# A change to a kernel

A Trainium2 kernel in raw Bass. Each change is traced through the code before it is run; then its result is given, and at the end why.

## The inputs

From the reference program:

~~~python
kernel_name = 'mk_gnn_preln_d4_gnn_r8_c592e9'
~~~

The reference program's inputs, by name, type and shape:

~~~text
x: float32 [2500, 256]
src: int32 [80000]
dst: int32 [80000]
edge_attr_256: float32 [80000, 256]
edge_type_8: int32 [80000]
L0_gnn_W_l: float32 [256, 256]
L0_gnn_W_r: float32 [256, 256]
L0_gnn_b_r: float32 [256]
L1_gnn_W1: float32 [256, 512]
L1_gnn_b1: float32 [512]
L1_gnn_bn_gamma: float32 [512]
L1_gnn_bn_beta: float32 [512]
L1_gnn_W2: float32 [512, 256]
L1_gnn_b2: float32 [256]
L1_gnn_ln_w: float32 [256]
L1_gnn_ln_b: float32 [256]
L1_gnn_gn_w: float32 [256]
L1_gnn_gn_b: float32 [256]
L1_gnn_gn_ms: float32 [256]
L2_gnn_weight: float32 [8, 256, 256]
L2_gnn_bias: float32 [256]
L3_gnn_W: float32 [256, 256]
L3_gnn_a_src: float32 [8, 32]
L3_gnn_a_dst: float32 [8, 32]
L3_gnn_gamma: float32 [256]
L3_gnn_beta: float32 [256]
~~~

## The kernel

This version passes the check below. Parts that the changes do not touch are left out, as marked.

~~~python
from contextlib import ExitStack
import concourse.bass as bass
from concourse import mybir
F32 = mybir.dt.float32
I32 = mybir.dt.int32
F16 = mybir.dt.float16
ALU = mybir.AluOpType
ACT = mybir.ActivationFunctionType
AX = mybir.AxisListType
def gnn_kernel(nc, a, out):
    N, D = a["x"].shape
    E = a["src"].shape[0]
    NW, WN = 20, 125
    GT, TE = 5, 128
    GE = GT * TE
    NG = E // GE
    RING = 5
    CHUNK = 5
    NCH = NG // CHUNK
# ... lines 20 to 33 left out
    with ExitStack() as ctx:
        def sb(name, shape, dt=F32):
            return ctx.enter_context(nc.sbuf_tensor(name, shape, dt))
        def sem(name):
            return ctx.enter_context(nc.semaphore(name))
        h_table = [nc.dram_tensor(f"h_table{l}", (N, D), F32, kind="Internal").ap() for l in range(2)]
        xt_table = nc.dram_tensor("xt_table", (R * N, D), F32, kind="Internal").ap()
        start_table = nc.dram_tensor("start_table", (NG + CHUNK, GE + 1), F32, kind="Internal").ap()
        dst_table = nc.dram_tensor("dst_table", (NG + CHUNK, GE), F32, kind="Internal").ap()
        edge_table = nc.dram_tensor("edge_table", (NG, 3), F32, kind="Internal").ap()
        part_table = nc.dram_tensor("part_table", (NG + CHUNK, 2 * DH), F32, kind="Internal").ap()
        max_table = nc.dram_tensor("max_table", (CH, 2 * NCH), F32, kind="Internal").ap()
        hh_table = nc.dram_tensor("hh_table", (N, DH), F32, kind="Internal").ap()
        x = sb("x", [WN, NW, D])
        h = sb("h", [WN, NW, D])
        acc = sb("acc", [WN, NW, DH])
        stats = sb("stats", [WN, NW, 6])
        mean_var = sb("mean_var", [WN, NW, 2])
        rstd = sb("rstd", [WN, NW])
        shift = sb("shift", [WN, NW])
        stage = sb("stage", [128, 2 * CHUNK * GT * DH])
        rows_att = stage[:].rearrange("p (r j c) -> p r j c", r=2 * CHUNK, j=GT)
        rows = stage[:, 0:RING * GT * DH].rearrange("p (r j c) -> p r j c", r=RING, j=GT)
        attr = stage[:, RING * GT * DH:RING * GT * (DH + D)].rearrange("p (r j c) -> p r j c", r=RING, j=GT)
        src_idx = sb("src_idx", [128, NG + 2 * CHUNK, GT], I32)
        rel_idx = sb("rel_idx", [128, NG + RING, GT], I32)
# ... lines 60 to 65 stand in the diff
        ones = sb("ones", [128, 128])
        hT = sb("hT", [128, KD, N])
        scratch = hT[:].rearrange("p k n -> p (k n)")
        onehot_t = scratch[0:WN, 0:GE]
        penalty = scratch[0:WN, GE:2 * GE]
        msg = scratch[:, 2 * GE:2 * GE + GT * DH].rearrange("p (j c) -> p j c", j=GT)
        diag = scratch[:, 2 * GE + GT * DH:2 * GE + GT * DH + H * TE].rearrange("p (h e) -> p h e", h=H)
        dst_rows = scratch[0:WN, 0:CHUNK * GE].rearrange("p (b e) -> p b e", b=CHUNK)
        node_sel = scratch[0:WN, CHUNK * GE:(CHUNK + 2) * GE].rearrange("p (b e) -> p b e", b=2)
        all_nodes = scratch[0:NG, 0:N]
        pieces = stage[0:NG, 0:2 * DH].rearrange("p (t c) -> p t c", t=2)
        piece_sel = stage[0:NG, CHUNK * GT * DH:CHUNK * GT * DH + 2 * N].rearrange("p (t n) -> p t n", t=2)
        dst_k = sb("dst_k", [128, NG, GT])
        tile_max = sb("tile_max", [WN, GT, H])
        node_ref = sb("node_ref", [WN, 2 * H])
        score = sb("score", [128, GT, H])
        s_dst = sb("s_dst", [WN, NW, H])
        s_dst_wide = sb("s_dst_wide", [WN, 2, 2 * CH - H])
        s_src_c = sb("s_src_c", [128, GT, CHUNK, H])
        neg_node = sb("neg_node", [WN, NW])
        piece_max = sb("piece_max", [CH, NCH, 2])
        edges_row = sb("edges_row", [H, NG, 3])
        edge_pen = sb("edge_pen", [H, 2 * NG + 1])
        unsorted = sb("unsorted", [1, 4])
        unsorted_i = sb("unsorted_i", [1, 1], I32)
# ... lines 91 to 133 left out
        raw = stage[0:NG, 0:3 * GE].bitcast(I32).rearrange("p (a e) -> p a e", a=3)
# ... lines 135 to 146 left out
        before = sb("before", [128, 128])
# ... lines 148 to 171 left out
        s_rows = [[sem(f"rows_gathered{l}_{b}") for b in range(RING)] for l in range(3)]
# ... lines 173 to 183 left out
        s_seen = sem("exponents_seen")
# ... lines 185 to 191 left out
        s_first, s_more, s_split, s_part = sem("group_summed_first"), sem("window_summed_more"), sem("pieces_split"), [sem(f"piece_written{b}") for b in range(CHUNK)]
# ... lines 193 to 201 left out
        s_share, s_prefix, s_digits, s_digits_t, s_moves = (sem(n) for n in ("shares_ready", "shares_summed", "digits_ready", "digits_turned", "moves_ready"))
        s_turn, s_turned, s_perm, s_posi = sem("turns_ready"), sem("edges_turned"), sem("permuted_out"), sem("positions_ready")
        s_begun = sem("gathers_begun")
        s_elu, s_elud, s_out = sem("elu_arg"), sem("elu_done"), sem("out_written")
        def row_bc(v, n):
            return v.rearrange("(a d) -> a d", a=1).broadcast_to([n, v.shape[0]])
        def pairs(eng, step):
            for b in range(2):
                step(0, b, True)
            with eng.Fori(1, NW // 2) as i:
                for b in range(2):
                    step(i, b, False)
        def rings(eng, step):
            with eng.Fori(0, NG // RING) as i:
                for b in range(RING):
                    step(i, b)
        def decoded(eng, word):
            why = "the list holds windows of nodes"
            first = nc.s_assert_within(eng.snap(word & 31), 0, NW - 1, skip_runtime_bounds_check_because=why)
            end = nc.s_assert_within(eng.snap((word >> 5) & 31), 1, NW, skip_runtime_bounds_check_because=why)
            return first, end
        def word_of(eng, g, by=0):
            return eng.value_load(spans[0:1, by, bass.ds(g, 1)], min_val=0, max_val=32 * NW + NW - 1)
        def window_word(eng, g, by=0):
            return decoded(eng, word_of(eng, g, by))
# ... lines 227 to 242 stand in the diff
            first_visit(first)
            with eng.If(eng.snap(end - first) > 1):
                second = nc.s_assert_within(eng.snap(first + 1), 1, NW - 1, skip_runtime_bounds_check_because=why)
                with eng.Fori(second, end) as w:
                    further_visit(w)
        def each_window(eng, g, first_visit, further_visit, by=0):
            visits_of(eng, window_word(eng, g, by), first_visit, further_visit)
        def chunks(eng, step):
            with eng.Fori(0, NCH // 2) as i:
                for p in range(2):
                    step(2 * i + p, i, p, False)
            step(NCH - 1, NCH // 2, 0, True)
        def by_order(eng, when_unsorted, when_sorted):
            eng.wait_ge(s_order, 1)
            is_unsorted = eng.value_load(unsorted_i[0:1, 0:1], min_val=0, max_val=1)
            with eng.If(is_unsorted > 0):
                when_unsorted()
            with eng.Else():
                when_sorted()
        def ring_before(b):
            return (b - 1) % RING
        class Visits:
            def __init__(self, eng, steps=1):
                self.most = steps * NG * NW + 1
                self.eng, self.reg = eng, eng.alloc_register(f"visits_{nc.next_id()}")
                eng.reg_mov(self.reg, 0)
            def next(self):
                self.eng.reg_add(self.reg, self.reg, 1)
                return self.now()
            def now(self):
                return self.eng.snap(self.reg, min_val=1, max_val=self.most)
# ... lines 274 to 277 left out
        def _(sp):
# ... lines 279 to 304 left out
            with nc.allow_non_contiguous_dma("three numbers a group"):
# ... lines 306 to 316 left out
            with sp.Fori(0, NG // RING - 1) as i:
# ... lines 318 to 342 left out
        def _(pool):
# ... lines 344 to 347 left out
            nc.gpsimd.memset(spans[:, :, NG:], 0)
            nc.gpsimd.memset(zeros[:], 0.0)
            nc.gpsimd.iota(place_of_group[:], [[GE - 1, 2]], base=0, channel_multiplier=GE, allow_small_or_imprecise_dtypes=True)
            nc.gpsimd.memset(before[:], 1.0)
# ... lines 352 to 361 left out
            nc.gpsimd.affine_select(out=before[:], in_=before[:], compare_op=ALU.is_gt, fill=0.0, base=0,
# ... lines 363 to 370 left out
            def gathers(l, table, width, written):
                for s, n in written:
                    pool.wait_ge(s, n)
                def step(i, b):
                    pool.wait_ge(s_slot[l], RING * i + b + 1)
                    pool.sem_inc(s_begun, 1)
                    for j in range(GT):
                        pool.indirect_dma_start(rows[:, b, j, 0:width], None, table,
                                                bass.IndirectOffsetOnAxis(ap=slot[:, b, j:j + 1], axis=0)
                                                ).then_inc(s_rows[l][b], 16)
                rings(pool, step)
# ... lines 382 to 395 left out
            def gather_att(c, i, p, tail):
                for b in range(CHUNK):
                    pool.wait_ge(s_slot[3], CHUNK * c + b + 1)
                    pool.sem_inc(s_begun, 1)
# ... lines 400 to 403 left out
            chunks(pool, gather_att)
        @block.scalar
        def _(act):
            def normed(l):
# ... lines 408 to 410 left out
                with act.Fori(0, NW) as w:
                    nc.scalar.activation(window(h, w), window(x, w), ACT.Relu,
                                         bias=shift[:, bass.ds(w, 1)], scale=rstd[:, bass.ds(w, 1)]).then_inc(s_h[l], 1)
            def turned(l, blocks):
                def step(i, b, first):
                    act.wait_ge(s_nt, NT_BASE[l] + 2 * i + b + 1)
                    if not first:
                        act.wait_ge(s_mm, MM_BASE[l] + MM_STEPS[l] * (2 * i + b - 1))
                    nc.scalar.activation(nodesT_b[:, b, 0:blocks * WN], bank[b][:, 0:blocks * WN], ACT.Copy
                                         ).then_inc(s_ntc, 1)
                pairs(act, step)
# ... lines 422 to 434 left out
            with act.Fori(0, NC) as c:
# ... lines 436 to 445 left out
            with act.Fori(0, NC) as c:
# ... lines 447 to 467 left out
            def attention_unsorted():
                visits = Visits(act)
                def visit(w):
                    v = visits.next()
# ... lines 472 to 478 left out
                with act.Fori(0, NG) as g:
                    each_window(act, g, visit, visit)
            def attention_sorted():
                visits = Visits(act)
# ... lines 483 to 487 left out
                                      start_table[bass.ds(CHUNK * c + b, 1), :].broadcast_to([H, GE + 1])).then_inc(s_pen3, 16)
                def select(b, word, loads):
                    act.wait_ge(s_drow[b], 16 * loads)
                    def visit(ahead):
                        def body(w):
                            v = visits.next()
                            act.wait_ge(s_sdst, act.snap(v + 1) if ahead else v)
                            nc.scalar.activation(s_dst_wide[:, b % 2, CH - H:CH], window(s_dst, w), ACT.Copy)
                            nc.scalar.activation(node_sel[:, b % 2, :], dst_rows[:, b, :], ACT.Abs, bias=neg_node[:, bass.ds(w, 1)])
                            act.drain()
                            nc.scalar.activation(node_sel[:, b % 2, :], node_sel[:, b % 2, :], ACT.Relu,
                                                 bias=ones[0:WN, 0:1], scale=-1.0).then_inc(s_sel, 1)
                        return body
                    visits_of(act, word, visit(b == 0), visit(True))
                def store_piece(c, b):
                    act.dma_start(part_table[bass.ds(CHUNK * c + CHUNK + b, 1), :].rearrange("a (t c) -> (a t) c", t=2),
                                  split[WN:WF, b, :]).then_inc(s_part[b], 16)
                def scores(c, i, p):
                    act.wait_ge(s_half[p], 16 * GT * CHUNK * (i + 1))
                    nc.scalar.activation(s_src_c[:], rows_att[:, CHUNK * p:CHUNK * p + CHUNK, :, D:DH].rearrange("p b j h -> p j b h"),
                                         ACT.Copy).then_inc(s_srcc, 1)
                    words.load(c + 1, 1 - p)
                    act.wait_ge(s_argc, c + 1)
                    nc.scalar.activation(run, top, ACT.Exp).then_inc(s_expc, 1)
                    load_penalties(c + 1)
                words = Words(act)
                act.wait_ge(s_ev, EV_BASE[3] + NW)
                for b in range(CHUNK - 2):
                    act.sem_inc(s_part[b], 16)
                for b in range(CHUNK):
                    load_dst(b, b)
                load_penalties(0)
                words.load(0, 0)
                for b in range(CHUNK):
                    select(b, words.of(0, b), 1)
                    act.wait_ge(s_sel, visits.now())
                    load_dst(CHUNK + b, b)
                scores(0, 0, 0)
                def step(c, i, p, tail):
                    act.wait_ge(s_wt, c + 1)
                    nc.scalar.activation(rows_att[:, CHUNK * p:CHUNK * p + CHUNK, :, D:DH].rearrange("p b j h -> p j b h"),
                                         weight_at[p], ACT.Copy).then_inc(s_wc, 1)
                    if not tail:
                        for b in range(CHUNK):
                            select(b, words.of(1 - p, b), c + 2)
                            act.wait_ge(s_sel, visits.now())
                            load_dst(CHUNK * c + 2 * CHUNK + b, b)
                        scores(c + 1, i + p, 1 - p)
                    act.wait_ge(s_split, CHUNK * c + CHUNK - 2)
                    act.sem_inc(s_seen, 1)
                    for b in (CHUNK - 2, CHUNK - 1):
                        store_piece(c - 1, b)
                    for b in range(CHUNK - 2):
                        store_piece(c, b)
                chunks(act, step)
                act.wait_ge(s_pen3, 16 * CHUNK * (NCH + 1))
                act.wait_ge(s_split, NG)
                for b in (CHUNK - 2, CHUNK - 1):
                    store_piece(NCH - 1, b)
                act.dma_start(max_table, piece_max[:].rearrange("p c t -> p (c t)")).then_inc(s_max_t, 16)
                for b in range(CHUNK):
                    act.wait_ge(s_part[b], 16 * (NCH + 1))
                act.dma_start(pieces.rearrange("p t c -> p (t c)"), part_table[CHUNK:CHUNK + NG, :]).then_inc(s_piece, 16)
                act.wait_ge(s_max_t, 16)
                with nc.allow_non_contiguous_dma("pairs of maxima"):
                    for b in range(CHUNK):
                        act.dma_start(level2.rearrange("p (c b t) -> p c b t", b=CHUNK, t=2)[:, :, b, :],
                                      max_table[H * b:H * b + H, :].rearrange("p (c t) -> p c t", t=2)).then_inc(s_max_r, 16)
                act.wait_ge(s_arg2, 1)
                nc.scalar.activation(run2, top2, ACT.Exp).then_inc(s_exp2, 1)
            by_order(act, attention_unsorted, attention_sorted)
            act.wait_ge(s_var, 5)
            nc.scalar.activation(rstd[:], rstd[:], ACT.Sqrt).then_inc(s_std, 1)
            act.wait_ge(s_elu, 1)
            nc.scalar.activation(acc[:, :, 0:D], acc[:, :, 0:D], ACT.Exp).then_inc(s_elud, 1)
        @block.tensor
        def _(pe):
            pe.wait_ge(s_const, 1)
            pe.wait_ge(s_flt, 2)
            for i, part in enumerate((flt[:, 0, :], flt[:, 1, :], flt[:, 3, :])):
                for j in range(GT):
                    q = i * GT + j
                    last = nc.tensor.transpose(bank[q // 4][:, 128 * (q % 4):128 * (q % 4) + NG],
                                               part[:, TE * j:TE * j + TE], ident[0:NG, 0:NG])
            last.then_inc(s_lists_t, 1)
            nc.tensor.transpose(bank[4][0:1, 0:NG], span_f[:, 2:3], ident[0:NG, 0:NG]).then_inc(s_lists_t, 1)
            pe.wait_ge(s_share, 1)
            nc.tensor.matmul(bank[5][0:NG, 0:NW], before[0:NG, 0:NG], share[:], start=True, stop=True)
            nc.tensor.matmul(bank[5][:, NW:2 * NW], ones[0:NG, :], share[:], start=True, stop=True).then_inc(s_prefix, 1)
            def turn(l, blocks):
                def step(i, b, first):
                    pe.wait_ge(s_nb, NB_BASE[l] + 2 * i + b + 1)
                    if not first:
                        pe.wait_ge(s_ntc, NTC_BASE[l] + 2 * i + b - 1)
                    for k in range(blocks):
                        last = nc.tensor.transpose(bank[b][:, WN * k:WN * k + WN], nodes_b[:, b, 128 * k:128 * k + 128],
                                                   ident[0:WN, 0:WN])
                    last.then_inc(s_nt, 1)
                return step
            def two_steps(first_step, second_step):
# ... lines 588 to 591 left out
                with pe.Fori(1, NW // 2) as i:
# ... lines 593 to 596 left out
            def sums(l, width, ready, after=lambda i, b: None):
                visits = Visits(pe)
                nc.tensor.matmul(bank[6][0:WN, 0:width], ident[:, 0:WN], zeros[:, 0:width], start=True, stop=True).then_inc(s_sum[l], 1)
                def step(i, b):
                    def visit(w):
                        pe.wait_ge(s_onehot[l], visits.next())
                        for j in range(GT):
                            last = nc.tensor.matmul(bank[6 + b % 2][0:WN, 0:width], onehot[b % 2][:, j, 0:WN], rows[:, b, j, 0:width],
                                                    start=(j == 0), stop=(j == GT - 1))
                        last.then_inc(s_sum[l], 1)
                    ready(i, b)
                    each_window(pe, RING * i + b, visit, visit, by=int(l == 2))
                    after(i, b)
                rings(pe, step)
# ... lines 611 to 659 left out
            with pe.Fori(1, NC) as c:
# ... lines 661 to 671 left out
            with pe.Fori(1, NC) as c:
# ... lines 673 to 710 left out
            def attention_unsorted():
                visits, tiles = Visits(pe), Visits(pe, GT)
                def group(b, p):
                    def visit(w):
                        v = visits.next()
                        pe.wait_ge(s_onehot[3], v)
                        for j in range(GT):
                            last = nc.tensor.transpose(bank[j // 4][0:WN, TE * (j % 4):TE * (j % 4) + TE], onehot[0][:, j, 0:WN], ident[:])
                        last.then_inc(s_oht, 1)
                        for j in range(GT):
                            pe.wait_ge(s_diag, tiles.next())
                            for q in range(2):
                                last = nc.tensor.matmul(bank[2 + q][0:WN, :], onehot[0][:, j, 0:WN],
                                                        diag[:, 4 * q:4 * q + 4, :].rearrange("p h e -> p (h e)"), start=True, stop=True)
                            last.then_inc(s_spread, 1)
                        pe.wait_ge(s_ohtc, v)
                        pe.wait_ge(s_ref, v)
                        for j in range(GT):
                            last = nc.tensor.matmul(bank[4][:, 2 * H * j:2 * H * j + 2 * H], onehot_t[:, TE * j:TE * j + TE],
                                                    node_ref[:], start=True, stop=True)
                        last.then_inc(s_back, 1)
                        pe.wait_ge(s_msg, v)
                        for j in range(GT):
                            last = nc.tensor.matmul(bank[6][0:WN, 0:DH], onehot[0][:, j, 0:WN], msg[:, j, :], start=(j == 0),
                                                    stop=(j == GT - 1))
                        last.then_inc(s_sum[3], 1)
                    return visit
                with pe.Fori(0, NG) as g:
                    each_window(pe, g, group(0, 0), group(0, 0))
            def attention_sorted():
                visits, spreads = Visits(pe), Visits(pe)
                def spread_s_dst(b, word):
# ... lines 743 to 751 left out
                    visits_of(pe, word, visit(b == 0), visit(False))
                def sum_group(c, p, b):
                    q = (CHUNK * p + b) % 2
                    def visit(done):
                        def body(w):
                            pe.wait_ge(s_onehot[3], visits.next())
# ... lines 758 to 763 left out
                    visits_of(pe, words.of(p, b), visit(s_first), visit(s_more))
# ... lines 765 to 770 left out
                words = Words(pe)
                words.load(0, 0)
                pe.sem_inc(s_sdst, 2)
                pe.sem_inc(s_more, 1)
                for b in range(CHUNK):
                    spread_s_dst(b, words.of(0, b))
                add_s_src(0)
                def step(c, i, p, tail):
                    words.load(c + 1, 1 - p)
                    pe.wait_ge(s_expc, c + 1)
                    pe.sem_inc(s_seen, 1)
                    for j in range(GT):
                        last = nc.tensor.transpose(weight_bank[p][:, CH * j:CH * j + CH], run[:, TE * j:TE * j + TE], ident[0:CH, 0:CH])
                    last.then_inc(s_wt, 1)
                    pe.wait_ge(s_lrelu, c + 1)
                    for b, spread in enumerate(((0, 1), (2, 3), (4,), (), ())):
                        sum_group(c, p, b)
                        if not tail:
                            for k in spread:
                                spread_s_dst(k, words.of(1 - p, k))
                            if 4 in spread:
                                add_s_src(c + 1)
                chunks(pe, step)
# ... lines 794 to 807 left out
        def _(dve):
# ... lines 809 to 830 left out
                dve.drain()
                V.tensor_reduce(rank[:, 0:2], cmp[:], AX.X, ALU.add)
                dve.drain()
                V.tensor_scalar(rank[:, 2:3], rank[:, 1:2], 1.0, 32.0, ALU.add, ALU.mult)
                dve.drain()
                V.tensor_tensor(span_f[:, 2:3], rank[:, 2:3], rank[:, 0:1], ALU.add)
                dve.drain()
            span(bounds[0:NG, 1:NW])
            V.tensor_copy(edges_of[:, 0:2], span_f[:, 0:2])
            V.tensor_copy(edges_of[:, 2:3], rank[:, 6:7])
            dve.drain()
            node = flt[:, 0, :]
            for t in range(2):
                V.tensor_scalar(above, node, edges_of[:, t:t + 1], None, ALU.is_equal)
                dve.drain()
                V.scalar_tensor_tensor(inside, node, (BIG, -BIG)[t], above, ALU.subtract, ALU.mult)
                dve.drain()
                V.tensor_tensor((order, flt[:, 3, :])[t], node, inside, ALU.subtract)
                dve.drain()
                node = order
            V.tensor_copy(span_f[:, 2:3], span_f[:, 2:3]).then_inc(s_flt, 1)
            dve.wait_ge(s_lists_t, 1)
            for i, t in enumerate((dst_f, src_idx, dst_k)):
                for j in range(GT):
                    q = i * GT + j
# ... lines 856 to 861 stand in the diff
            V.tensor_reduce(unsorted[:, 0:1], seq[0:1, 2, :], AX.X, ALU.max)
            dve.drain()
            V.tensor_reduce(unsorted[:, 1:2], edge_pen[0:1, 0:NG - 1], AX.X, ALU.max)
            dve.drain()
            V.tensor_tensor(unsorted_i[:], unsorted[:, 0:1], unsorted[:, 1:2], ALU.max).then_inc(s_order, 1)
            dve.drain()
            V.memset(edge_pen[:], -BIG)
            dve.drain()
            between = edge_pen[:, 0:2 * NG].rearrange("p (g t) -> p t g", t=2)
            V.tensor_tensor(between[:, 1, :], seq[:, 0, :], seq[:, 1, :], ALU.not_equal)
            V.tensor_tensor(between[:, 0, 1:NG], seq[:, 1, 0:NG - 1], seq[:, 0, 1:NG], ALU.not_equal)
            dve.drain()
            V.tensor_scalar(edge_pen[:, 1:2 * NG], edge_pen[:, 1:2 * NG], -BIG, None, ALU.mult)
            def statistics(w, of):
                V.bn_stats(stats[:, bass.ds(w, 1), :].rearrange("p w s -> p (w s)"), of)
            def norm(l):
                dve.drain()
                for w in range(NW):
                    V.bn_aggr(mean_var[:, w, :], stats[:, w, :])
                dve.drain()
                V.tensor_scalar_add(rstd[:], mean_var[:, :, 1], EPS).then_inc(s_var, 1)
                dve.wait_ge(s_std, l + 1)
                V.reciprocal(rstd[:], rstd[:])
                dve.drain()
                V.scalar_tensor_tensor(shift[:], mean_var[:, :, 0], -1.0, rstd[:], ALU.mult, ALU.mult).then_inc(s_rstd, 1)
# ... lines 887 to 900 left out
            def window_register():
                reg = dve.alloc_register(f"window_{nc.next_id()}")
                dve.reg_mov(reg, 0)
                return reg
            def held(reg):
                return nc.s_assert_within(dve.snap(reg), 0, NW - 1, skip_runtime_bounds_check_because="it holds a window of nodes")
            def hold(reg, w):
                dve.reg_add(reg, dve.snap(w), 0)
            def sums(l, width, idx, before, after=lambda i, b: None):
                for b in range(RING - 1):
                    fill_slot(idx, b, b, l)
                visits, pending = Visits(dve), window_register()
# ... lines 913 to 915 left out
                def add_pending(b):
                    w = held(pending)
                    dve.drain()
                    dve.wait_ge(s_sum[l], visits.now())
                    V.tensor_tensor(acc[:, bass.ds(w, 1), 0:width].rearrange("p w d -> p (w d)"),
                                    acc[:, bass.ds(w, 1), 0:width].rearrange("p w d -> p (w d)"),
                                    bank[6 + b % 2][0:WN, 0:width], ALU.add)
                def step(i, b):
                    g = RING * i + b
                    last = ring_before(b)
                    before(i, b)
                    def first_visit(w):
                        visits.next()
                        if last % 2 != b % 2:
                            onehots(g, w, l, b % 2, nodes)
                            add_pending(last)
                        else:
                            add_pending(last)
                            onehots(g, w, l, b % 2, nodes)
                        hold(pending, w)
                        fill_slot(idx, g + RING - 1, last, l)
                    def further_visit(w):
                        visits.next()
                        add_pending(b)
                        onehots(g, w, l, b % 2, nodes)
                        hold(pending, w)
                    each_window(dve, g, first_visit, further_visit, by=int(l == 2))
                    after(i, b)
                rings(dve, step)
                visits.next()
                add_pending(RING - 1)
            dve.wait_ge(s_x, 16)
            with dve.Fori(0, NW) as w:
# ... lines 949 to 952 left out
            with dve.Fori(1, NW) as w:
# ... lines 954 to 987 left out
            ints = lambda t: t.bitcast(I32)
# ... lines 989 to 1033 left out
            def staged_and_taken(stage_, take):
# ... lines 1035 to 1038 left out
                with dve.Fori(1, NW // 2) as i:
# ... lines 1040 to 1073 left out
            with dve.Fori(0, NC) as c:
# ... lines 1075 to 1090 left out
            with dve.Fori(0, NC) as c:
# ... lines 1092 to 1153 left out
            def stage_h(l):
                def step(i, b, first):
                    dve.wait_ge(s_h[l], 2 * i + b + 1)
                    if not first:
                        dve.wait_ge(s_nt, NT_BASE[l] + 2 * i + b - 1)
                    V.tensor_copy(nodes_b[:, b, 0:D], window(h, 2 * i + b)).then_inc(s_nb, 1)
                return step
# ... lines 1161 to 1188 left out
            V.tensor_copy(spans[0:1, 1, 0:NG], bank[6][0:1, 0:NG]).then_inc(s_lists, 1)
# ... lines 1190 to 1197 left out
            with dve.Fori(0, NW) as w:
# ... lines 1199 to 1221 left out
            def attention_unsorted():
                visits, tiles = Visits(dve), Visits(dve, GT)
                V.memset(run_max[:], -BIG)
                dve.drain()
                def group(c, p, i):
                    def run_group(b):
                        g = CHUNK * c + b
                        rows_b = rows_att[:, bass.ds(b + CHUNK * p, 1), :, :].rearrange("p r j c -> p (r j) c")
                        def visit(w):
                            v = visits.next()
# ... lines 1232 to 1266 left out
                            V.scalar_tensor_tensor(score[:], score[:], SLOPE, score[:], ALU.mult, ALU.max)
                            dve.drain()
                            V.tensor_tensor(score[:], score[:], back[:, :, H:2 * H], ALU.subtract)
                            dve.drain()
                            V.tensor_scalar_min(score[:], score[:], 0.0).then_inc(s_arg, 1)
                            dve.wait_ge(s_exp, v)
                            V.tensor_copy(msg[:, :, D:DH], weight[:])
                            V.tensor_tensor(msg[:, :, 0:D].rearrange("p j (h d) -> p j h d", h=H),
                                            rows_b[:, :, 0:D].rearrange("p j (h d) -> p j h d", h=H),
                                            weight[:].rearrange("p j (h e) -> p j h e", e=1).broadcast_to([128, GT, H, HD]), ALU.mult
                                            ).then_inc(s_msg, 1)
                            dve.wait_ge(s_dexp, v)
                            V.tensor_tensor(heads(mine[:, 0:D]), heads(mine[:, 0:D]),
                                            decay[:].rearrange("p (h d) -> p h d", d=1).broadcast_to([WN, H, HD]), ALU.mult)
                            V.tensor_tensor(mine[:, D:DH], mine[:, D:DH], decay[:], ALU.mult)
                            dve.drain()
                            dve.wait_ge(s_sum[3], v)
                            V.tensor_tensor(mine, mine, bank[6][0:WN, 0:DH], ALU.add)
                            dve.drain()
                        each_window(dve, g, visit, visit)
                        V.tensor_copy(slot[:, bass.ds(b + CHUNK * p, 1), :].rearrange("p g j -> p (g j)"),
                                      src_idx[:, bass.ds(g + 2 * CHUNK, 1), :].rearrange("p g j -> p (g j)")).then_inc(s_slot[3], 1)
                    return run_group
                def step(c, i, p, tail):
                    with dve.Fori(0, CHUNK) as b:
# ... lines 1292 to 1302 stand in the diff
                    dve.wait_ge(s_first, done)
                    dve.wait_ge(s_more, seen)
                    mine = acc[:, bass.ds(w, 1), :].rearrange("p w d -> p (w d)")
                    V.tensor_tensor(mine, mine, bank[5 + q][0:WN, 0:DH], ALU.add)
                    dve.wait_ge(s_part[b], stored)
                    last = V.tensor_copy(split[96:WF, b, :], bank[5 + q][96:WF, 0:DH])
                    if closing:
                        last.then_inc(s_split, 1)
                        fill_slot(src_idx, CHUNK * c + b + 2 * CHUNK, CHUNK * p + b, 3)
                def backwards(t):
                    return t[:, ::-1]
                def maxima(penalties, level_, run_, top_):
                    n = level_.shape[1]
                    V.tensor_tensor_scan(run_, penalties[:, 0:n], level_, -BIG, ALU.add, ALU.max)
                    dve.drain()
                    V.tensor_tensor_scan(backwards(top_), backwards(penalties[:, 1:n + 1]), backwards(run_), -BIG, ALU.add, ALU.max)
                    dve.drain()
                def scores(c):
                    dve.wait_ge(s_pre, c + 1)
                    V.tensor_scalar(level, pre, SLOPE, None, ALU.mult)
                    dve.drain()
                    V.tensor_tensor(level, pre, level, ALU.max).then_inc(s_lrelu, 1)
                    dve.drain()
                    dve.wait_ge(s_pen3, 16 * CHUNK * (c + 1))
                    maxima(pen_att, level, run, top)
                    V.tensor_copy(piece_max[:, bass.ds(c, 1), :].rearrange("p c t -> p (c t)"), top[:, ::GE - 1])
                    dve.drain()
                    V.tensor_tensor(top, level, top, ALU.subtract).then_inc(s_argc, 1)
                words = Words(dve)
                words.load(0, 0)
                scores(0)
                def group(c, p, b, before):
                    q = (CHUNK * p + b) % 2
                    def first_visit(w):
                        onehots_att(CHUNK * c + b, w, q, dst_k, WF)
                        if b == 0:
                            dve.wait_ge(s_wc, c + 1)
                        mine = rows_att[:, CHUNK * p + b, :, 0:D].rearrange("p j (h d) -> p j h d", h=H)
                        V.tensor_tensor(mine, mine,
                                        weight_at[p][:, :, b, :].rearrange("p j (h e) -> p j h e", e=1).broadcast_to([128, GT, H, HD]),
# ... lines 1343 to 1371 stand in the diff
                V.tensor_tensor(node_of(all_nodes), bounds[0:NG, 0:NW].rearrange("p (w n) -> p w n", n=1).broadcast_to([NG, NW, WN]),
                                lanes[0:NG, 0:WN].rearrange("p (w n) -> p w n", w=1).broadcast_to([NG, NW, WN]), ALU.add)
                dve.drain()
                for t in range(2):
                    V.tensor_scalar(piece_sel[:, t, :], all_nodes, edges_of[:, t:t + 1], None, ALU.is_equal)
                dve.wait_ge(s_max_r, 16 * CHUNK)
                maxima(edge_pen, level2, run2, top2)
                V.tensor_tensor(top2, level2, top2, ALU.subtract).then_inc(s_arg2, 1)
                dve.wait_ge(s_piece, 16)
                dve.wait_ge(s_w2, 1)
                share_of = second.rearrange("p t (h e) -> p t h e", e=1)
                for t in range(2):
                    V.tensor_tensor(heads(pieces[:, t, 0:D]), heads(pieces[:, t, 0:D]), share_of[:, t, :, :].broadcast_to([NG, H, HD]), ALU.mult)
                V.tensor_tensor(pieces[:, :, D:DH], pieces[:, :, D:DH], second, ALU.mult).then_inc(s_scaled, 1)
                def join(i, b, first):
                    w = 2 * i + b
                    dve.wait_ge(s_join, w + 1)
                    mine = acc[:, bass.ds(w, 1), :].rearrange("p w d -> p (w d)")
                    V.tensor_tensor(mine, mine, bank[5 + b][0:WN, 0:DH], ALU.add).then_inc(s_joined, 1)
                pairs(dve, join)
                dve.drain()
            by_order(dve, attention_unsorted, attention_sorted)
            V.tensor_scalar_max(s_dst[:], acc[:, :, D:DH], 1e-30)
            dve.drain()
            V.reciprocal(s_dst[:], s_dst[:])
# ... lines 1397 to 1403 left out
            with dve.Fori(0, NW) as w:
# ... lines 1405 to 1407 left out
            with dve.Fori(0, NW) as w:
# ... lines 1409 to 1441 left out
~~~

## The check

Each version is built for the chip and then run in the instruction-level simulator with its race detector on. The run must end, and the outputs must be finite and agree with the reference within bounds. A version can fail by a data race, a semaphore race, a deadlock, NaN or inf, wrong values, a read of memory that it has not written, or a refusal by the build. The simulator fills memory that was never written with NaN and refuses most reads of bytes that still belong to an earlier tile.

## Change 1, to the kernel above

~~~diff
--- before.py
+++ after.py
@@ -60,6 +60,8 @@
         dst_f = sb("dst_f", [128, NG, GT])
         slot = sb("slot", [128, 2 * CHUNK, GT], I32)
         spans = sb("spans", [1, 2, NG + CHUNK], I32)
+        chunk_spans = sb("chunk_spans", [1, NCH + 1, 2], I32)
+        shifted = sb("shifted", [1, NCH + 1, CHUNK], I32)
         src_f = sb("src_f", [128, NG, GT])
         lanes = sb("lanes", [128, WF])
         ident = sb("ident", [128, 128])
@@ -227,16 +229,17 @@
         class Words:
             def __init__(self, eng):
                 self.eng = eng
-                self.regs = [[eng.alloc_register(f"word_{nc.next_id()}") for _ in range(CHUNK)] for _ in range(2)]
+                self.regs = [[eng.alloc_register(f"word_{nc.next_id()}") for _ in range(2)] for _ in range(2)]
                 for half in self.regs:
                     for reg in half:
                         eng.reg_mov(reg, 0)
             def load(self, c, p):
-                for b in range(CHUNK):
-                    word = word_of(self.eng, CHUNK * c + b)
-                    self.eng.reg_add(self.regs[p][b], self.eng.snap(word), 0)
+                for k in range(2):
+                    word = self.eng.value_load(chunk_spans[0:1, bass.ds(c, 1), k], min_val=0, max_val=2 ** 30 - 1)
+                    self.eng.reg_add(self.regs[p][k], self.eng.snap(word), 0)
             def of(self, p, b):
-                return decoded(self.eng, self.eng.snap(self.regs[p][b], min_val=0, max_val=32 * NW + NW - 1))
+                word = self.eng.snap(self.regs[p][b // 3], min_val=0, max_val=2 ** 30 - 1)
+                return decoded(self.eng, self.eng.snap(word >> (10 * (b % 3))) if b % 3 else word)
         def visits_of(eng, first_end, first_visit, further_visit):
             first, end = first_end
             why = "the list holds windows of nodes"
@@ -856,6 +859,15 @@
                     V.tensor_copy(t[:, 0:NG, j], bank[q // 4][:, 128 * (q % 4):128 * (q % 4) + NG])
             dve.wait_ge(s_lists_t, 2)
             V.tensor_copy(spans[0:1, 0, 0:NG], bank[4][0:1, 0:NG]).then_inc(s_lists, 1)
+            dve.drain()
+            by_chunk = spans[0:1, 0, :].rearrange("p (c b) -> p c b", b=CHUNK)
+            for b in range(CHUNK):
+                V.tensor_single_scalar(shifted[:, :, b], by_chunk[:, :, b], 10 * (b % 3), ALU.logical_shift_left)
+            dve.drain()
+            for k in range(2):
+                V.tensor_tensor(chunk_spans[:, :, k], shifted[:, :, 3 * k], shifted[:, :, 3 * k + 1], ALU.bitwise_or)
+            dve.drain()
+            V.tensor_tensor(chunk_spans[:, :, 0], chunk_spans[:, :, 0], shifted[:, :, 2], ALU.bitwise_or)
             dve.wait_ge(s_edge_row, 16)
             seq = edges_row[:].rearrange("p g t -> p t g")
             V.tensor_tensor(edge_pen[0:1, 0:NG - 1], seq[0:1, 1, 0:NG - 1], seq[0:1, 0, 1:NG], ALU.is_gt)
@@ -1292,11 +1304,11 @@
                         group(c, p, i)(b)
                 chunks(dve, step)
             def attention_sorted():
-                visits, more, pending = Visits(dve), Visits(dve), window_register()
+                visits, more, pending = Visits(dve), Visits(dve), [window_register() for _ in range(2)]
                 more.next()
                 def add_pending(c, b, p, closing):
                     q = (CHUNK * p + b) % 2
-                    w = held(pending)
+                    w = held(pending[q])
                     seen = more.now()
                     done, stored = dve.snap(CHUNK * c + b + 1), dve.snap(16 * (c + 1))
                     dve.drain()
@@ -1343,29 +1355,22 @@
                                         ALU.mult).then_inc(s_msgc, 1)
                         if before:
                             add_pending(*before, True)
-                        hold(pending, w)
+                        hold(pending[q], w)
                     def further_visit(w):
                         add_pending(c, b, p, False)
                         more.next()
                         onehots_att(CHUNK * c + b, w, q, dst_k, WF)
-                        hold(pending, w)
+                        hold(pending[q], w)
                     visits_of(dve, words.of(p, b), first_visit, further_visit)
-                def step(c, i, p, before, tail):
+                def step(c, i, p, tail):
                     for b in range(CHUNK):
-                        group(c, p, b, before)
-                        before = (c, b, p)
-                        if b == 2 and not tail:
-                            add_pending(*before, True)
-                            before = None
-                            words.load(c + 1, 1 - p)
-                            scores(c + 1)
-                step(0, 0, 0, None, False)
-                with dve.Fori(0, NCH // 2 - 1) as i:
-                    step(2 * i + 1, i, 1, (2 * i, CHUNK - 1, 0), False)
-                    step(2 * i + 2, i, 0, (2 * i + 1, CHUNK - 1, 1), False)
-                step(NCH - 2, NCH // 2 - 1, 1, (NCH - 3, CHUNK - 1, 0), False)
-                step(NCH - 1, NCH // 2, 0, (NCH - 2, CHUNK - 1, 1), True)
-                add_pending(NCH - 1, CHUNK - 1, 0, True)
+                        group(c, p, b, (c, b - 1, p) if 0 < b < CHUNK - 1 else None)
+                    if not tail:
+                        words.load(c + 1, 1 - p)
+                        scores(c + 1)
+                    add_pending(c, CHUNK - 2, p, True)
+                    add_pending(c, CHUNK - 1, p, True)
+                chunks(dve, step)
                 node_of = lambda t: t.rearrange("p (w n) -> p w n", w=NW)
                 for b in range(CHUNK):
                     dve.wait_ge(s_drow[b], 16 * (NCH + 1))
~~~

### Trace

**Step 1. The diff, hunk by hunk.**
- Hunk 1: two int32 SBUF tensors on partition 0, `chunk_spans` [1, NCH+1, 2] and `shifted` [1, NCH+1, CHUNK].
- Hunk 2: `Words` keeps 2 registers per half instead of 5, loads from `chunk_spans`, and `of` shifts by `10 * (b % 3)`.
- Hunk 3: DVE builds `shifted` and `chunk_spans` from `spans[0:1, 0, :]`, after the copy that increments `s_lists`.
- Hunk 4: `pending` becomes two registers, indexed by q.
- Hunk 5: the DVE group loop is rewritten. `scores(c + 1)` moves from after group 2 to after group 4, and groups 3 and 4 close after it. The peeled steps become `chunks(dve, step)`.

**Step 2. Space and shapes.** The new tensors take 28 bytes per chunk on a partition, which is small. `(c b)` over NG+CHUNK gives NCH+1 rows of 5, matching both tensors. The largest index is `words.load(c + 1, ...)` on PE in the tail, c+1 = NCH, inside NCH+1 rows.

**Step 3. Does the packing lose bits?** A word is at most 32·20+19 = 659, below 1024. Three words at shifts 0, 10, 20 stay below 2^30, matching `max_val=2 ** 30 - 1`. Registers: b=0,1,2 go to `b // 3` = 0 and b=3,4 to 1. The ORs put shifted 0|1|2 into k=0 and 3|4 into k=1. `decoded` masks with 31 after `>> 5`, so neighbours above bit 10 are discarded. Shifts and ORs are exact on the 32-bit lane, as the Trainium skill's page on DVE scalar operands and raw-bit mode states. The operands are VectorE int32 in SBUF, which is legal.

**Step 4. Are the bytes written before they are read?** On DVE there is a drain after the `spans` copy, one after the shifts, and one between the two rounds of OR. The pad `spans[:, :, NG:]` comes from `nc.gpsimd.memset(spans[:, :, NG:], 0)`, early on Pool. DVE has waited `s_lists_t` 2, and PE waited `s_const` 1 before that. The increment of `s_const` is in left-out lines, so that one link cannot be closed from print. Readers of `chunk_spans` sit inside `by_order`, behind `act.wait_ge`-style `eng.wait_ge(s_order, 1)`. That increment follows `V.tensor_reduce(unsorted...)` and two printed drains, so the last OR is complete. This is ordered for ACT, PE and DVE itself.

**Step 5. Two pending registers: do banks and windows match?** q = (5p+b)%2. For p=0 it runs 0,1,0,1,0; for p=1 it runs 1,0,1,0,1. Group 3 and group 4 therefore hold different registers and different banks `bank[5 + q]`. Group 4 uses the bank of group 2, which was read by `add_pending(c, 2, p, True)` in group 3's first visit. The next chunk's group 0 uses group 3's bank, read at the end of the chunk before. No bank or onehot buffer is reused too early.

**Step 6. The wait on `s_more`.** `seen = more.now()` at the late `add_pending(c, 3, ...)` also covers group 4's further visits. PE runs `sum_group` 3 and 4 in step c once DVE has signalled the onehots, so those increments arrive without the late closing. This wait can be met.

**Step 7. `scores(c + 1)` at its new place.** It waits `s_pre` ≥ c+2. PE's `add_s_src(c + 1)` follows `sum_group(c, p, 2)`, and needs ACT's selects and `s_srcc`. ACT reaches `s_srcc` before `act.wait_ge(s_argc, ...)`. Group 2's onehots are issued before the scores. Satisfied, provided DVE gets there.

**Step 8. The wait on `s_part[b]`: can DVE get there?** `add_pending` holds `dve.wait_ge(s_part[b], stored)` with stored = 16(c+1), outside `if closing`, so it also runs for `closing=False`.
- Increments: ACT gives 16 up front only `for b in range(CHUNK - 2)`, that is b = 0, 1, 2. For b = 3, 4 the first increment is `store_piece(c - 1, b)` in ACT's step c.
- In ACT's `step(c, ...)`, that store stands after `scores(c + 1, i + p, 1 - p)`, which holds `act.wait_ge(s_argc, c + 1)`; with its argument being c+1, the value is c+2.
- `s_argc` reaches c+2 only by DVE's `scores(c + 1)`.

The closings `add_pending(c, CHUNK - 2, p, True)` and `add_pending(c, CHUNK - 1, p, True)` come after `scores(c + 1)`, and group 4 has `before` None. So the one-window case is in order.

The remaining caller is `further_visit`: `add_pending(c, b, p, False)`, run inside `group(c, p, b, ...)` whenever `end - first > 1`. For b = 3 or 4 it now runs before `scores(c + 1)`.

**Step 9. By hand, chunk 0, group 3 spanning two windows.**
- `s_part[3]` = 0 and `s_argc` = 1, from DVE's initial `scores(0)`.
- DVE: groups 0, 1, 2 pass, with `s_part[0..2]` = 16. Group 3's first visit closes group 2, then holds its window.
- DVE: `further_visit` waits `s_first` ≥ 4, which PE supplies, then `s_part[3]` ≥ 16.
- ACT in step(0): selects for chunk 1, `scores(1, ...)`, `act.wait_ge(s_argc, 2)`. It stands there; `store_piece(-1, 3)` is behind it on the same queue.
- DVE's `scores(1)` is behind the wait on `s_part[3]`.

Each waits for the other. In the old order `scores(c + 1)` ran after b == 2, before groups 3 and 4, so ACT could go on to store.

A middle chunk c behaves alike: `s_part[3]` has 16c from stores through chunk c-2, DVE asks for 16(c+1), and the missing 16 come from `store_piece(c - 1, 3)` behind `s_argc` ≥ c+2. In the tail ACT does not call `scores`, so the last chunk is free of it.

**Step 10. Does such a group occur?** The 20 windows of 125 nodes leave 19 boundaries in the dst-sorted edge list, and groups are cut every 640 edges regardless of windows. Two of five positions in a chunk are affected. A group inside which a boundary falls has `end - first > 1`. All 19 missing positions 3 and 4 (outside the tail chunk) would be very unlikely. The condition needs the sorted branch; whether the drawn `dst` is sorted is not in print, though the kernel's heavier machinery is built for it.

**Step 11. Weighing.** The packing, the banks, the registers and the `s_more` counts hold up. The `s_const` link is unseen but shows no fault. The cycle DVE `s_part[3 or 4]` → ACT store → `s_argc` → DVE `scores(c + 1)` does not depend on the schedule; it needs only one split group at b = 3 or 4. The forecast is a hang in the sorted attention.

Verdict before the run: it deadlocks (chance of passing: 7 in 100).

### Result

The version deadlocked.

~~~text
DeadlockException: Deadlock detected!
simulate(): machine quiescent with 27 timeline(s) still parked — deadlock:
  Core 0: DVE waits for ACT, ACT waits for DVE.
  The program has branches, so an instruction said to be still to come may never run.
  Core 0: DVE is stuck at I-10958 (TensorCopy, kernel.py:1320): piece_written3 (Sem205) is 80 and must be >= 96. ACT I-2219 (DMACopy, kernel.py:506) adds 16 on each pass of its loop, and ACT is stuck in that loop at I-2663; 3 more instructions would add to it.
  Core 0: ACT is stuck at I-2663 (Activation, kernel.py:514): chunk_exponents (Sem194) is 6 and must be >= 7. DVE I-10575 (TensorTensor, ke
~~~

## Trying a fix

Steps 8 and 9 found this: DVE waits for `piece_written3` at 96 (now 80), in chunk 5; ACT waits for `chunk_exponents` at 7 (now 6). The repair can free `further_visit` from `s_part[b]`; its `split` copy is dead, since the closing copy overwrites the same bytes.

~~~diff
--- before.py
+++ after.py
@@ -1317,8 +1317,7 @@
                     mine = acc[:, bass.ds(w, 1), :].rearrange("p w d -> p (w d)")
                     V.tensor_tensor(mine, mine, bank[5 + q][0:WN, 0:DH], ALU.add)
-                    dve.wait_ge(s_part[b], stored)
-                    last = V.tensor_copy(split[96:WF, b, :], bank[5 + q][96:WF, 0:DH])
                     if closing:
-                        last.then_inc(s_split, 1)
+                        dve.wait_ge(s_part[b], stored)
+                        V.tensor_copy(split[96:WF, b, :], bank[5 + q][96:WF, 0:DH]).then_inc(s_split, 1)
                         fill_slot(src_idx, CHUNK * c + b + 2 * CHUNK, CHUNK * p + b, 3)
                 def backwards(t):
~~~

Non-closing visits no longer wait for a store, so DVE reaches `scores(c + 1)`. By then groups 0 to 2 are closed and `s_split` is 5c+3, so ACT passes both waits and stores positions 3 and 4 of the previous chunk before DVE closes those groups. Every closing copy stays guarded. The remaining risk is an ordering in left-out lines of `onehots_att` or `sum_group` that the deadlock hid; nothing printed suggests one. Chance of passing: 85 in 100.

The patched version passed the check.

The run confirms that the patched version ends with the right values and no race reported; it was not run on a chip. The patch cures the fault: it removes a wait and a copy that only the closing visit needs, and adds no order. It gives up no part of the change. Calling `scores(c + 1)` after `b == 2` again would also break the cycle, but would take back part of the new order.

## Why change 1 failed

The rule is from the code: a wait must not need an increment queued, on another engine, behind a wait that this engine itself satisfies only later. Before the change, `scores(c + 1)` ran after `b == 2`, so no visit of groups 3 and 4 stood in front of it. A chip would hang too, as the Trainium skill's page on debugging hangs lists unsatisfiable semaphore waits as a cause (not run).

The trace in hindsight. The forecast was right, and by the real cause. Steps 8 and 9 decided it, and their count for a middle chunk holds in the message.

Step 9's chunk 0 was a hypothetical start; the run passed chunks 0 to 4 and met the first such group at chunk 5, position 3. Step 10 guessed that a split group occurs at position 3 or 4 and left the sorted branch open; the message settles both. Step 4's `s_const` link and step 6's use of `sum_group` rest partly on left-out lines. The patched version ran to the end without a fault there, but neither was tested alone.

To carry over. When a reordering moves a producer past later work on one engine, check every wait in that work, including those in rarely taken branches such as `further_visit`, for an increment queued behind the moved producer's own consumer.
